# A change to a kernel

A Trainium2 kernel in raw Bass for eight cores. Each change is traced through the code before it is run; then its result is given, and at the end why.

## The inputs

From the reference program:

~~~python
kernel_name = 'mk_seq_preln_d1_jaxref_1024_f6c294'
def setup_inputs(seed: int = 0):
    np.random.seed(seed)
    _w = jnp.asarray
    def _L0_attn_setup():
        import jax, jax.numpy as jnp
        import numpy as np
        B, S, D, G = (2, 2048, 1024, 8)
        key = jax.random.key(seed)
        ks = jax.random.split(key, 7)
        w = 0.02
        return {'hidden_states': jax.random.normal(ks[0], (B, S, D), jnp.float32), 'Wq': jax.random.normal(ks[1], (D, D), jnp.float32) * w, 'bq': jax.random.normal(ks[2], (D,), jnp.float32) * w, 'Wk': jax.random.normal(ks[3], (D, D), jnp.float32) * w, 'bk': jax.random.normal(ks[4], (D,), jnp.float32) * w, 'Wv': jax.random.normal(ks[5], (D, D), jnp.float32) * w, 'bv': jax.random.normal(ks[6], (D,), jnp.float32) * w}
    _L0_attn_in = _L0_attn_setup()
    def _L0_ffn_setup():
        import jax, jax.numpy as jnp
        import numpy as np
        DIM = 1024
        def _reference_tuple_inner(x, W_r, W_k, W_v, mu_r, mu_k):
            B, T, C = x.shape
            x_prev = jnp.concatenate([jnp.zeros((B, 1, C), x.dtype), x[:, :-1, :]], axis=1)
            xr = mu_r * x + (1.0 - mu_r) * x_prev
            xk = mu_k * x + (1.0 - mu_k) * x_prev
            r = jax.nn.sigmoid(jnp.einsum('btc,dc->btd', xr, W_r))
            k = jnp.einsum('btc,dc->btd', xk, W_k)
            k_act = jnp.square(jax.nn.relu(k))
            out = r * jnp.einsum('btc,dc->btd', k_act, W_v)
            new_state = x[:, -1, :]
            return (out, new_state)
        key = jax.random.key(seed)
        ks = jax.random.split(key, 6)
        B, T, C = (8, 2048, DIM)
        x = jax.random.normal(ks[0], (B, T, C), dtype=jnp.float32)
        s = 1.0 / np.sqrt(C)
        W_r = jax.random.uniform(ks[1], (C, C), jnp.float32, -s, s)
        W_k = jax.random.uniform(ks[2], (C, C), jnp.float32, -s, s)
        W_v = jax.random.uniform(ks[3], (C, C), jnp.float32, -s, s)
        mu_r = jax.random.uniform(ks[4], (C,), jnp.float32)
        mu_k = jax.random.uniform(ks[5], (C,), jnp.float32)
        return {'x': x, 'W_r': W_r, 'W_k': W_k, 'W_v': W_v, 'mu_r': mu_r, 'mu_k': mu_k}
    _L0_ffn_in = _L0_ffn_setup()
    _d = {
        "L0_attn_hidden_states": _L0_attn_in["hidden_states"],
        "L0_attn_Wq": _L0_attn_in["Wq"],
        "L0_attn_bq": _L0_attn_in["bq"],
        "L0_attn_Wk": _L0_attn_in["Wk"],
        "L0_attn_bk": _L0_attn_in["bk"],
        "L0_attn_Wv": _L0_attn_in["Wv"],
        "L0_attn_bv": _L0_attn_in["bv"],
        "L0_ffn_W_r": _L0_ffn_in["W_r"],
        "L0_ffn_W_k": _L0_ffn_in["W_k"],
        "L0_ffn_W_v": _L0_ffn_in["W_v"],
        "L0_ffn_mu_r": _L0_ffn_in["mu_r"],
        "L0_ffn_mu_k": _L0_ffn_in["mu_k"],
    }
    _x0 = _d["L0_attn_hidden_states"]
    _d["L0_attn_hidden_states"] = jax.random.normal(jax.random.fold_in(jax.random.key(seed), 1), (4, 4096, 1024), dtype=_x0.dtype)
    del _x0
    return _d
~~~

## The kernel

This version passes the check below. Parts that the changes do not touch are left out, as marked.

~~~python
import numpy as np
import ml_dtypes
import concourse.bass as bass
import concourse.mybir as mybir
from concourse.bass_utils import run_bass_kernel_spmd
F32 = mybir.dt.float32
BF16 = mybir.dt.bfloat16
I32 = mybir.dt.int32
AF = mybir.ActivationFunctionType
OP = mybir.AluOpType
AX = mybir.AxisListType
D = 1024
T = 4096
NH = 8
EPS = 1e-5
W = 228
NSL = 9
NQ = W * NSL
GW = NH * W
NBLK = 4
KPB = 8
SEGS = NBLK * NSL
NIT = SEGS * KPB
NB = NIT // 4
LAG = 10
# ... lines 26 to 62 stand in the diff
    nc = bass.Bass("TRN2", target_bir_lowering=False)
    x_h = nc.dram_tensor("x", [T, D], F32, kind="ExternalInput")
    wq_h = nc.dram_tensor("wq", [256, 4096], F32, kind="ExternalInput")
    wk_h = nc.dram_tensor("wk", [256, 4096], F32, kind="ExternalInput")
# ... lines 67 to 69 left out
    bv_h = nc.dram_tensor("bvrow", [1, D], F32, kind="ExternalInput")
    ident_h = nc.dram_tensor("ident", [128, 128], BF16, kind="ExternalInput")
    identf_h = nc.dram_tensor("identf", [128, 128], F32, kind="ExternalInput")
    out_h = nc.dram_tensor("out", [2048, D], F32, kind="ExternalOutput")
    qd = nc.dram_tensor("qd", [128, NH * NQ], BF16)
    ctxd = nc.dram_tensor("ctxd", [128, NSL * GW], F32)
    wfd = [nc.dram_tensor("wfd%d" % i, [D, D], BF16) for i in range(3)]
    x_rows = x_h.ap()
    def at(name, cols, dt, off):
        return nc.alloc_sbuf_tensor_at(name, [128, cols], dt, offset=off)
    c0 = [BASE]
    def const(name, cols, dt):
        size = cols * (2 if dt == BF16 else 4)
        t = at(name, cols, dt, c0[0])
        c0[0] += (size + 31) // 32 * 32
        assert c0[0] <= KV0
# ... lines 86 to 93 stand in the diff
    veps = const("veps", 4, F32)
    rstd = const("rstd", 4, F32)
    nbias = const("nbias", 4, F32)
    mhalf = const("mhalf", 1, F32)
    epsb = const("epsb", 1, F32)
    fr = const("fr", 32, F32)
    frs = const("frs", 32, F32)
    frp = const("frp", 32, F32)
    expo = const("expo", 32, F32)
    bnd = const("bnd", 32, F32)
    xq4 = const("xq4", 8 * 16, BF16)
    flag = const("flag", 8, I32)
# ... lines 106 to 108 left out
    vN = [at("vN%d" % i, KPB * D, BF16, KV0 + 32768 * i + 16384) for i in range(2)]
    wk = at("wk", 8 * D, BF16, WK0)
    wv = at("wv", 8 * D, BF16, WV0)
    wq = at("wq", 8 * D, BF16, KV0 + 49152)
# ... lines 113 to 125 stand in the diff
    gram = [at("gram%d" % i, D, BF16, A0 + 16384 + 2048 * i) for i in range(2)]
    gsq = [at("gsq%d" % i, D, F32, A0 + 24576 + 4096 * i) for i in range(2)]
# ... lines 128 to 138 stand in the diff
    xn2 = [at("xn2_%d" % i, D, BF16, XN0 + 2048 * i) for i in range(2)]
    xT = [at("xT%d" % i, 2048, BF16, o) for i, o in enumerate((KV0 + 24576, EG0 + 8192))]
    pT = [at("pT%d" % i, 2048, BF16, o) for i, o in enumerate((KV0 + 28672, EG0 + 12288))]
    kact = [at("kact%d" % i, 2048, BF16, EG0 + 16384 + 4096 * i) for i in range(2)]
# ... lines 143 to 147 left out
    ps = nc.alloc_psum_tensor("ps", [128, 4096], F32)
    def bank(i, n=512):
        return ps[:, i * 512:i * 512 + n]
# ... lines 151 to 156 left out
    def psap(off, dims):
        return bass.AP(ps, off, [[4096, 128]] + dims)
    def sem(name):
        return nc.alloc_semaphore("k_" + name)
    d_cst, d_bv, d_mini = sem("d_cst"), sem("d_bv"), sem("d_mini")
    d_xs = [sem("d_xs%d" % i) for i in range(8)]
    d_w = [sem("d_w%d" % i) for i in range(6)]
    d_x = [sem("d_x%d" % i) for i in range(2)]
    d_tr = [sem("d_tr%d" % i) for i in range(2)]
    d_qe = [sem("d_qe%d" % i) for i in range(8)]
# ... lines 167 to 173 stand in the diff
    d_xl = [sem("d_xl%d" % i) for i in range(7)]
    d_out = [sem("d_out%d" % i) for i in range(6)]
# ... lines 176 to 182 stand in the diff
    s_d1, s_d2, s_dn, s_ln, s_rc = sem("d1"), sem("d2"), sem("den"), sem("ln"), sem("recip")
    s_pr, s_ea, s_ed = sem("prob"), sem("evact"), sem("evdve")
    s_ct, s_x1, s_nb, s_nm, s_t2, s_te = (sem("cturn"), sem("x1"), sem("nbias"), sem("norm2"),
                                          sem("turn2"), sem("turn2ev"))
# ... lines 187 to 206 stand in the diff
            stats_at[p], root_at[p + 1], norm_at[p + 2] = [4 * c + 2 * half], [4 * c + 2 * half], [4 * c + 2 * half]
    tiles = ["H"] + list(range(16))
    row0 = {t: (0 if t == "H" else 1 + 128 * t) for t in tiles}
# ... lines 210 to 218 left out
    def fbank_free(e, kind, c, i):
        n = f_at[kind, c, i]
        if n >= 5:
            k2, c2, i2 = fseq[n - 5]
            if k2 == "K":
                e.wait_ge(s_rl, c2 * 8 + i2 + 1)
            elif k2 == "R":
                e.wait_ge(s_sg, c2 * 4 + i2 + 1)
# ... lines 227 to 234 stand in the diff
    def pe_program(e):
        def begin(key):
            u = use[key]
            if u >= 2:
                e.wait_ge(s_dr, u - 1)
            return 2 * (u % 2)
        def turn(t):
# ... lines 242 to 249 left out
            r.then_inc(s_fill, 1)
# ... lines 251 to 254 left out
        def inputs_ready(c):
            if c < 2:
                e.wait_ge(s_dr, use["T", 4 * c + 3] + 1)
            else:
                e.wait_ge(d_tr[c % 2], 64 * (c // 2))
        def unit(kind, c, i, b):
            x = xnT[c % 2]
# ... lines 262 to 274 stand in the diff
                for cj in range(8):
                    r = e.matmul(bank(b), w[:, cj * D + i * 128:cj * D + i * 128 + 128],
                                 x[:, cj * 512:cj * 512 + 512], start=(cj == 0), stop=(cj == 7))
            return r
        def pair(kind, c, p):
            b = begin((kind, c, p))
            inputs_ready(c)
            unit(kind, c, 2 * p, b).then_inc(s_half, 1)
            unit(kind, c, 2 * p + 1, b + 1).then_inc(s_fill, 1)
        def mini_queries():
            b = begin(("QM",))
            e.wait_ge(s_dr, use["T", 8] + 1)
# ... lines 287 to 292 left out
            r.then_inc(s_fill, 1)
# ... lines 294 to 304 left out
        def gram_squares(a):
# ... lines 306 to 312 left out
            r.then_inc(s_fill, 1)
        def sum_squares():
            b = begin(("O",))
            e.wait_ge(s_fr, 4)
            e.matmul(bank(b, 32), ones[:], fr[:], start=True, stop=True).then_inc(s_fill, 1)
        for key in start:
# ... lines 319 to 327 left out
                mini_queries()
            else:
                pair(*key)
# ... lines 331 to 363 stand in the diff
            r.then_inc(s_cx, 1)
        for n in range(NIT):
            m = n - LAG
# ... lines 367 to 374 left out
                ctx(m, 0)
                ctx(m, 1)
            else:
# ... lines 378 to 388 stand in the diff
                e.wait_ge(d_ci[i % 3], 32 * (i // 3 + 1))
# ... lines 390 to 396 stand in the diff
        def turn2(t):
            i = order[t]
# ... lines 399 to 414 left out
        def r_u(c, i):
            b, cp, tt, dh = fbank("R", c, i), c % 2, i // 2, i % 2
# ... lines 417 to 424 left out
        def v_u(c, i):
            b, cp, tt, dh = fbank("V", c, i), c % 2, i // 2, i % 2
# ... lines 427 to 430 left out
            for dj in range(8):
                r = e.matmul(bank(b), kact[cp][:, dj * 256 + tt * 128:dj * 256 + tt * 128 + 128],
                             wvT[:, dj * D + dh * 512:dj * D + dh * 512 + 512], start=(dj == 0), stop=(dj == 7))
            r.then_inc(s_vu, 1)
        for j in range(LAG):
# ... lines 436 to 441 stand in the diff
                ctx_turn(0)
            if j == 7:
# ... lines 444 to 461 left out
    def act_program(e):
        def cast(k):
            w = (wk, wq, wv)[k // 2]
            e.wait_ge(d_w[k], 16)
            e.activation(ap(w, 4 * D + (k % 2) * 512, [[D, 4], [1, 512]]),
                         ap(stage[k], 4 * 512, [[512, 4], [1, 512]]), AF.Copy).then_inc(s_wa, 1)
        def drain_of(key):
            u = use[key]
            e.wait_ge(s_fill, u + 1)
            return 2 * (u % 2)
# ... lines 472 to 481 stand in the diff
                    e.wait_ge(s_qc, i + 1)
                return e.activation(qse[i][:], bank(b), AF.Identity, bias=cvec[:, i:i + 1])
            if c == 3 or i >= 2:
                e.wait_ge(d_qt[i % 2], 16 * (4 * (c - 2) + i // 2))
            return e.activation(qst[i % 2][:], bank(b), AF.Identity, bias=cvec[:, i:i + 1])
        def pair_evict(kind, c, p):
            b = 2 * (use[kind, c, p] % 2)
            e.wait_ge(s_half, pair_no[kind, c, p] + 1)
            r = unit_evict(kind, c, 2 * p, b)
            if kind == "Q":
# ... lines 492 to 498 stand in the diff
        e.wait_ge(d_cst, 48)
        for key in start:
            if key[0] == "T":
                b, t = drain_of(key), key[1]
                if t == 8:
                    e.activation(xq4[:], bank16(b)[:, 0:128], AF.Copy).then_inc(s_dr, 1)
                else:
                    e.activation(ap(xnT[t // 4], (t % 4) * 128, [[512, 8], [1, 128]]), bank16(b)[:, 0:1024],
                                 AF.Copy).then_inc(s_dr, 1)
            elif key[0] == "G":
                b = drain_of(key)
                e.activation(gram[key[1]][:], ps[:, b * 512:b * 512 + 1024], AF.Copy).then_inc(s_dr, 1)
            elif key[0] == "GG":
                b = drain_of(key)
                e.activation(gsq[key[1]][:], ps[:, b * 512:b * 512 + 1024], AF.Square).then_inc(s_dr, 1)
            elif key[0] == "O":
                b = drain_of(key)
                e.activation(frs[:], bank(b, 32), AF.Copy).then_inc(s_dr, 1)
            elif key[0] == "QM":
                b = drain_of(key)
# ... lines 519 to 521 left out
                r.then_inc(s_dr, 1)
            else:
                pair_evict(*key)
            if key in cast_after:
# ... lines 526 to 534 stand in the diff
                    e.wait_ge(s_wd, 6)
# ... lines 536 to 546 stand in the diff
            def recip(b):
                e.wait_ge(s_ln, b + 1)
                if b >= 2:
                    e.wait_ge(s_pr, 2 * (b - 2) + 2)
                e.activation(rr[b % 2][:], den[b % 2][:], AF.Exp, scale=-1.0).then_inc(s_rc, 1)
            def evacuate(s):
                e.wait_ge(s_cx, 2 * (KPB * s + KPB - 1) + 1)
                if 0 < s <= NSL:
# ... lines 555 to 561 stand in the diff
                e.activation(veps[:, 0:2], ap(mv, 2 * (t % 4) + 1, [[2, 2]]), AF.Ln,
                             bias=epsb[:, 0:1]).then_inc(s_lv, 1)
                e.wait_ge(s_lv, k + 1)
                e.activation(rstd[:, t % 4:t % 4 + 2], veps[:, 0:2], AF.Exp, scale=-0.5).then_inc(s_ra, 1)
            for n in range(NIT + 1):
                m, b, j = n - LAG, n // 4, n % 4
                if n >= NIT:
                    if n == NIT:
# ... lines 570 to 588 stand in the diff
        e.wait_ge(s_flag, 1)
        over = e.alloc_register("over_scalar")
        e.reg_load(over, flag[0:1, 0:1])
# ... lines 592 to 595 left out
        def norm2(t):
            i = order[t]
            sl = i % 4
# ... lines 599 to 601 left out
            e.activation(xn2[i % 2][:], x1[xslot[t]][:], AF.Identity,
                         bias=nbias[:, sl:sl + 1], scale=rstd[:, sl:sl + 1]).then_inc(s_nm, 1)
        def turn2_evict(t):
            i = order[t]
            e.wait_ge(s_t2, i + 1)
            if t == "H":
                e.activation(ap(pT[0], 0, [[256, 8]]), cols16(2)[:, :, 0], AF.Identity,
                             scale=cvec[:, 32:33]).then_inc(s_te, 1)
# ... lines 610 to 637 left out
        def sigm(c, i):
            tt, dh = i // 2, i % 2
# ... lines 640 to 666 left out
    def dve_program(e):
        def stats(src, n, rows=128):
            sl = n % 4
# ... lines 670 to 673 left out
        def aggr(n, sl, rows=128):
            s4 = n % 4
            e.bn_aggr(mv[0:rows, sl * 2:sl * 2 + 2], bn12[0:rows, s4 * 12:s4 * 12 + 12]).then_inc(s_mv, 1)
        def norm(dst, src, sl, rows=128):
            e.tensor_scalar(dst[0:rows, :], src[0:rows, :], mv[0:rows, sl * 2:sl * 2 + 1],
                            rstd[0:rows, sl:sl + 1], op0=OP.subtract, op1=OP.mult).then_inc(s_xn, 1)
# ... lines 680 to 690 left out
        def first_norm(t):
            e.wait_ge(s_rs, t + 1)
            if t >= 2:
                e.wait_ge(s_dr, use["T", t - 2] + 1)
            norm(xn[t % 2], xs[t], t % 4)
# ... lines 696 to 702 stand in the diff
        for t in range(4):
            if t + 1 < 4:
# ... lines 705 to 717 left out
        e.wait_ge(s_dr, use["T", 6] + 1)
        norm(xn[0], xt[0], 0, 16)
        cast(1)
        cast(2)
        e.wait_ge(d_cst, 48)
# ... lines 723 to 735 stand in the diff
            else:
                e.wait_ge(s_dr, use["Q", 0, i // 2] + 1)
            e.tensor_copy(ap(qsl, i * W, [[GW, 2], [1, W]]), ap(qse[i], 0, [[W, 2], [1, W]])).then_inc(s_qc, 1)
# ... lines 739 to 744 left out
        for a in range(2):
            e.wait_ge(s_dr, use["GG", a] + 1)
            e.tensor_reduce(fr[:, 8 * a:8 * a + 8], ap(gsq[a], 0, [[128, 8], [1, 128]]), axis=AX.X,
                            op=OP.add).then_inc(s_fr, 1)
        e.wait_ge(s_pw, 1)
        e.scalar_tensor_tensor(bnd[:, 0:16], frp[:, 0:16], 32.0, frp[:, 16:32],
                               op0=OP.mult, op1=OP.add).then_inc(s_fr, 1)
        e.wait_ge(s_fr, 5)
        e.tensor_tensor(bnd[:, 16:24], bnd[:, 0:8], bnd[:, 8:16], op=OP.mult).then_inc(s_fr, 1)
        e.wait_ge(s_fr, 6)
        e.tensor_reduce(bnd[:, 24:25], bnd[:, 16:24], axis=AX.X, op=OP.max).then_inc(s_fr, 1)
        e.wait_ge(s_fr, 7)
        e.tensor_scalar(flag[:, 0:1], bnd[:, 24:25], SCORE_LIMIT, None, op0=OP.is_gt).then_inc(s_flag, 1)
# ... lines 758 to 764 stand in the diff
                                op=OP.max).then_inc(s_gd, 1)
                e.wait_ge(s_gd, 2 * n + 1)
                e.tensor_tensor(both, both, ap(mtree, 0, [[0, 4], [0, 2], [1, W]]),
                                op=OP.subtract).then_inc(s_gd, 1)
# ... lines 769 to 788 stand in the diff
                e.wait_ge(s_rc, b + 1)
                e.tensor_tensor(dst, dst, ap(rr[b % 2], h * 2 * W, [[W, 2], [0, 8], [1, W]]),
                                op=OP.mult).then_inc(s_pr, 1)
            def evacuate(s):
                e.wait_ge(s_cx, 2 * (KPB * s + KPB - 1) + 2)
                if 0 < s <= NSL:
# ... lines 795 to 801 stand in the diff
                    stats(xt[k], t + k + 1)
                    if t >= 12:
# ... lines 804 to 811 left out
            for n in range(NIT + 7):
                b, j = n // 4, n % 4
                if safe and n < NIT:
# ... lines 815 to 823 stand in the diff
                    pair_stats(t)
                for t in norm_at.get(n, []):
# ... lines 826 to 831 stand in the diff
        over = e.alloc_register("over_vector")
        e.reg_load(over, flag[0:1, 0:1])
# ... lines 834 to 837 left out
        def add2(t):
# ... lines 839 to 842 left out
            e.tensor_tensor(xx[:], ps[:, 0:1024], xx[:], op=OP.add).then_inc(s_x1, 1)
# ... lines 844 to 848 left out
        def nbias2(t):
            i = order[t]
            sl = i % 4
# ... lines 852 to 879 left out
        def v_out(c, i):
            tt, dh, t = i // 2, i % 2, 2 * c + i // 2
# ... lines 882 to 884 left out
            if t >= 1:
                e.wait_ge(s_fin, 2 * (t - 1) + dh + 1)
            e.tensor_tensor(ft[dh][:], bank(fbank("V", c, i)), rsb[tt][:, dh * 512:(dh + 1) * 512],
                            op=OP.mult).then_inc(s_ml, 1)
            if dh == 1:
                xx = x1[xslot[t]]
                e.wait_ge(s_ml, n)
                e.tensor_tensor(xx[:, 0:512], xx[:, 0:512], ft[0][:], op=OP.add).then_inc(s_fin, 1)
                e.wait_ge(s_ml, n + 1)
                e.tensor_tensor(xx[:, 512:1024], xx[:, 512:1024], ft[1][:], op=OP.add).then_inc(s_fin, 1)
        add2("H")
        add2(0)
        add2(1)
# ... lines 898 to 904 stand in the diff
        add2(2)
        add2(3)
# ... lines 907 to 919 left out
    def pool_program(e):
        def rstd_of(k, n, sl, rows=128):
            e.wait_ge(s_mv, n + 1)
            e.tensor_scalar(veps[0:rows, sl:sl + 1], mv[0:rows, sl * 2 + 1:sl * 2 + 2], EPS, None,
                            op0=OP.add).then_inc(s_ve, 1)
# ... lines 925 to 951 stand in the diff
            add_ctx(s)
            if s < NSL + 12:
                wi, r4 = (s - NSL) // 4, (s - NSL) % 4
# ... lines 955 to 958 left out
    def sp_program(e):
# ... lines 960 to 965 left out
        def load_x(t):
            if t >= 10:
                e.wait_ge(s_xn, t)
            e.dma_start(xt[t % 2][:], x_rows[t * 128:(t + 1) * 128, :]).then_inc(d_x[t % 2], 16)
        def turn_x(t):
# ... lines 971 to 981 stand in the diff
            src = qse[i] if c < 2 else qst[i % 2]
            e.dma_start(bass.AP(qd, i * NQ + c * 512, [[NH * NQ, 128], [1, 512]]),
                        src[:]).then_inc(d_qe[i] if c < 2 else d_qt[i % 2], 16)
        def load_q(s):
            sl = s % NSL
            if s < NSL:
# ... lines 988 to 991 left out
                else:
                    for k in range(2):
                        e.wait_ge(d_qt[k], 64 * (c - 1))
# ... lines 995 to 1010 stand in the diff
            n0 = min(128, (s0 + 1) * W - r0)
            for r, n, k in ((r0, n0, 0), (r0 + n0, 128 - n0, n0)):
# ... lines 1013 to 1018 left out
            e.dma_start(x1[xslot[t]][:], x_rows[r0:r0 + 128, :]).then_inc(d_xl[i % 7], 16)
        def load_wf(wi, dst):
            e.wait_ge(d_wf[wi], 64)
            e.dma_start(ap(dst, 0, [[D, 8], [1, D]]),
                        wfd[wi].ap().rearrange("(cj p) d -> p cj d", p=128)).then_inc(d_fl[wi], 16)
# ... lines 1024 to 1026 left out
        for dst, src in ((cvec, cvec_h), (ident, ident_h), (identf, identf_h)):
            e.dma_start(dst[:], src.ap()).then_inc(d_cst, 16)
# ... lines 1029 to 1031 left out
        for t in range(4, 8):
            e.dma_start(xs[t][:], x_rows[t * 128:(t + 1) * 128, :]).then_inc(d_xs[t], 16)
        e.dma_start(xt[0][0:16, :], x_rows[2048:2064, :]).then_inc(d_mini, 16)
# ... lines 1035 to 1041 stand in the diff
            for i in range(8):
# ... lines 1043 to 1049 stand in the diff
                turn_x(t)
                turn_x(t + 1)
                if t + 2 < 32:
# ... lines 1053 to 1073 stand in the diff
            load_tile(t)
        e.wait_ge(s_cx, 2 * NIT)
        for t in (4, 5):
# ... lines 1077 to 1102 left out
def _in_maps(inputs):
# ... lines 1104 to 1123 left out
    for c in range(8):
        bi, half = c // 2, c % 2
# ... lines 1126 to 1132 left out
def kernel(**inputs):
# ... lines 1134 to 1137 left out
    for c in range(8):
        bi, half = c // 2, c % 2
        out[bi, half * 2048:(half + 1) * 2048] = np.asarray(res.results[c]["out"])
    return out
~~~

## The check

Each version is built for the chip and then run in the instruction-level simulator with its race detector on. The run must end, and the outputs must be finite and agree with the reference within bounds. A version can fail by a data race, a semaphore race, a deadlock, NaN or inf, wrong values, a read of memory that it has not written, or a refusal by the build. The simulator fills memory that was never written with NaN and refuses most reads of bytes that still belong to an earlier tile. The race detector takes semaphore waits and drains, with what follows from them, as order. Queue order serves between TensorE's matmuls and transposes, except in the row-tile case below; on another engine it does not order a compute instruction's write after an earlier compute instruction's read, whatever the distance. It also counts as data races, when nothing orders them, two engines on one PSUM bank and 32-partition quadrant, reads included; two matmuls from different row tiles of one tiling mode into one bank and quadrant; and two Pool instructions in which different Q7 cores both read or both write the same 16 partitions, the cores being counted from each operand's start partition. A wait on an engine's compute instruction covers its earlier compute instructions. Most reads of SBUF or PSUM bytes last written under another tensor's name are refused, padding included.

## Change 1, to the kernel above

~~~diff
--- before.py
+++ after.py
@@ -26,37 +26,37 @@
 RING = 6
 SCORE_LIMIT = 60.0 * 32.0
 BASE = 16512
-CONST_BYTES = 4096
+CONST_BYTES = 2368
 KV0 = BASE + CONST_BYTES
 WK0 = KV0 + 65536
 WV0 = WK0 + 16384
 XNT0 = WV0 + 16384
 XN0 = XNT0 + 16384
 XT0 = XN0 + 4096
-QST0 = XT0 + 8192
-BVZ0 = QST0 + 2048
-A0 = BVZ0 + 2048
+BVB0 = XT0 + 8192
+A0 = BVB0 + 4096
 QSL0 = A0
 RR0 = QSL0 + 7296
 DEN0 = RR0 + 3648
 D10 = DEN0 + 7296
 CXO0 = D10 + 7296
-EG0 = CXO0 + 7296
+C670 = CXO0 + 5472
+EG0 = C670 + 3648
 MT0 = EG0 + 43776
 assert MT0 + 912 <= 229376
 def unit_plan():
     after = {}
-    early = [("V", c, p) for c in (0, 1) for p in range(4)]
-    early += [("Q", c, p) for c in (2, 3) for p in range(4)]
-    early += [("K", c, p) for c in (2, 3) for p in range(4)]
-    early += [("V", c, p) for c in (2, 3) for p in range(4)]
+    early = [("V", c, i) for c in (0, 1) for i in range(8)]
+    early += [("Q", c, i) for c in (2, 3) for i in range(8)]
+    early += [("K", c, i) for c in (2, 3) for i in range(8)]
+    early += [("V", c, i) for c in (2, 3) for i in range(8)]
     for n, u in enumerate(early):
-        after[2 * n + 1] = u
+        after[n] = u
     for blk in (1, 2):
         c0 = 2 * blk + 2
-        late = [(kind, c, p) for kind in "KV" for c in (c0, c0 + 1) for p in range(4)]
+        late = [(kind, c, i) for kind in "KV" for c in (c0, c0 + 1) for i in range(8)]
         for n, u in enumerate(late):
-            after[72 * blk + 4 * n + 1] = u
+            after[72 * blk + 4 * (n // 2) + 1 + n % 2] = u
     return after
 PREP = {2: (2, 8), 3: (14, 19), 4: (56, 60), 5: (66, 78), 6: (123, 129), 7: (139, 147)}
 def build_nc():
@@ -86,8 +86,6 @@
         return t
     ident = const("identsb", 128, BF16)
     identf = const("identfsb", 128, F32)
-    ones = const("onesb", 128, F32)
-    oneb = const("onebf", 128, BF16)
     cvec = const("cvecsb", 40, F32)
     bn12 = const("bn12", 4 * 12, F32)
     mv = const("mv", 4 * 2, F32)
@@ -113,13 +111,14 @@
     xnT = [at("xnT%d" % i, 8 * 512, BF16, XNT0 + 8192 * i) for i in range(2)]
     xn = [at("xn%d" % i, D, BF16, XN0 + 2048 * i) for i in range(2)]
     xt = [at("xt%d" % i, D, F32, XT0 + 4096 * i) for i in range(2)]
-    qst = [at("qst%d" % i, 512, BF16, QST0 + 1024 * i) for i in range(2)]
-    bvz = at("bvz", D, BF16, BVZ0)
+    qst = [at("qst%d" % i, 512, BF16, KV0 + 32768 + 14336 + 1024 * i) for i in range(2)]
+    bvb = at("bvb", D, F32, BVB0)
     qsl = at("qsl", 2 * GW, BF16, QSL0)
     rr = [at("rr%d" % i, 4 * W, BF16, RR0 + 1824 * i) for i in range(2)]
     den = [at("den%d" % i, 4 * W, F32, DEN0 + 3648 * i) for i in range(2)]
     d1 = at("d1", 16 * W, BF16, D10)
-    cxo = at("cxo", GW, F32, CXO0)
+    cxo = at("cxo", 6 * W, F32, CXO0)
+    c67 = [at("c67_%d" % i, 2 * W, F32, C670 + 1824 * i) for i in range(2)]
     eg = [at("eg%d" % i, 2 * GW, BF16, EG0 + 7296 * i) for i in range(RING)]
     mtree = at("mtree", W, F32, MT0)
     xs = [at("xs%d" % i, D, F32, A0 + 4096 * i) for i in range(8)]
@@ -128,11 +127,11 @@
     stage = [at("stage%d" % i, 8 * 512, F32, o) for i, o in enumerate(
         (EG0, EG0 + 16384, KV0 + 32768, KV0 + 16384, EG0, EG0 + 16384))]
     qse = [at("qse%d" % i, 512, BF16, EG0 + 32768 + 1024 * i) for i in range(8)]
-    bvhi = at("bvhi", D, BF16, EG0 + 40960)
+    ones = at("ones", 128, F32, EG0 + 43008)
     wkT = at("wkTs", 8 * D, BF16, WK0)
     wrT = at("wrTs", 8 * D, BF16, WV0)
     wvT = at("wvTs", 8 * D, BF16, KV0)
-    x1o = [KV0 + 16384, KV0 + 20480, XT0, XT0 + 4096, EG0, EG0 + 4096, QST0]
+    x1o = [KV0 + 16384, KV0 + 20480, XT0, XT0 + 4096, EG0, EG0 + 4096, BVB0]
     x1 = [at("x1_%d" % i, D, F32, o) for i, o in enumerate(x1o)]
     cxi = [at("cxi%d" % i, D, F32, XNT0 + 4096 * i) for i in range(3)]
     diff = at("diff", 2048, BF16, XNT0 + 12288)
@@ -167,7 +166,7 @@
     d_qt = [sem("d_qt%d" % i) for i in range(2)]
     d_qm = sem("d_qm")
     d_ql = [sem("d_ql%d" % i) for i in range(2)]
-    d_cx, d_ca = sem("d_cx"), sem("d_ca")
+    d_cx, d_ca, d_c7, d_a7 = sem("d_cx"), sem("d_ca"), sem("d_c7"), sem("d_a7")
     d_wf = [sem("d_wf%d" % i) for i in range(3)]
     d_fl = [sem("d_fl%d" % i) for i in range(3)]
     d_ci = [sem("d_ci%d" % i) for i in range(3)]
@@ -176,7 +175,9 @@
     s_one, s_bn, s_mv, s_ve, s_rs = sem("ones"), sem("bn"), sem("mv"), sem("veps"), sem("rstd")
     s_xn, s_wd, s_wa = sem("xn"), sem("wcastd"), sem("wcasta")
     s_lv, s_ra = sem("lnvar"), sem("rstda")
-    s_bz, s_fr, s_pw, s_flag = sem("bvz"), sem("fr"), sem("pow"), sem("flag")
+    s_fr, s_pw, s_flag = sem("fr"), sem("pow"), sem("flag")
+    s_sf, s_ex, s_uf, s_ua, s_uv = (sem("scores"), sem("exps"), sem("unitfilled"), sem("unitact"), sem("unitdve"))
+    s_67 = sem("sum67")
     s_fill, s_dr, s_half = sem("filled"), sem("drained"), sem("halffilled")
     s_qh, s_qc = sem("queryhalf"), sem("querycopy")
     s_cx, s_gd = sem("ctx"), sem("guard")
@@ -187,20 +188,31 @@
     s_df, s_mk, s_mr = sem("diff"), sem("mixk"), sem("mixr")
     s_ku, s_ru, s_vu = sem("kunit"), sem("runit"), sem("vunit")
     s_rl, s_sq, s_sg, s_ml, s_fin = sem("relu"), sem("square"), sem("sigm"), sem("mul"), sem("fin")
-    start = [("T", t) for t in range(4)] + [("K", 0, 0), ("K", 0, 1)] + [("T", t) for t in range(4, 9)]
-    start += [("K", 1, 0), ("K", 1, 1), ("K", 0, 2), ("K", 0, 3), ("K", 1, 2), ("K", 1, 3), ("G", 0)]
+    start = [("T", t) for t in range(4)] + [("K", 0, 0), ("K", 0, 1)] + [("T", t) for t in range(4, 8)]
+    start += [("K", 1, 0), ("K", 1, 1), ("K", 0, 2), ("T", 8), ("K", 0, 3), ("K", 1, 2), ("K", 1, 3), ("G", 0)]
     start += [("Q", 0, p) for p in range(4)] + [("G", 1), ("QM",), ("Q", 1, 0), ("GG", 0), ("GG", 1)]
     start += [("Q", 1, 1), ("O",), ("Q", 1, 2), ("Q", 1, 3)]
     after = unit_plan()
-    stream = list(start)
-    for n in range(NIT):
-        stream += [("S", n, 0), ("S", n, 1)] + ([after[n]] if n in after else [])
-    use = {key: u for u, key in enumerate(stream)}
-    pair_no = {key: k for k, key in enumerate(key for key in stream if key[0] in "KQV" and len(key) == 3)}
-    last_of_chunk = {}
-    for key in stream:
-        if key[0] in "KQV" and len(key) == 3:
-            last_of_chunk[key[1]] = use[key]
+    use = {key: u for u, key in enumerate(start)}
+    pair_no = {key: k for k, key in enumerate(key for key in start if key[0] in "KQ" and len(key) == 3)}
+    burst_at = {4 * b + 11: b for b in range(NB)}
+    ustream = []
+    for n in range(NIT + LAG):
+        if n in burst_at:
+            ustream.append(("B", burst_at[n]))
+        if n in after:
+            ustream.append(after[n])
+    uidx = {key: u for u, key in enumerate(ustream)}
+    by_act = {key: k for k, key in enumerate(key for key in ustream if key[0] != "V")}
+    by_dve = {key: k for k, key in enumerate(key for key in ustream if key[0] == "V")}
+    def bank4_free(e, key):
+        u = uidx[key]
+        if u:
+            last = ustream[u - 1]
+            if last[0] == "V":
+                e.wait_ge(s_uv, by_dve[last] + 1)
+            else:
+                e.wait_ge(s_ua, by_act[last] + 1)
     norm_at, stats_at, root_at = {}, {}, {}
     for c, pair in PREP.items():
         for half, p in enumerate(pair):
@@ -227,8 +239,10 @@
             else:
                 e.wait_ge(s_ml, c2 * 4 + i2 + 1)
         elif n == 0:
-            e.wait_ge(s_dr, len(stream))
-        elif n <= 2:
+            e.wait_ge(s_ex, 2 * NIT)
+        elif n == 1:
+            e.wait_ge(s_ua, len(by_act))
+        elif n <= 3:
             e.wait_ge(s_ea, SEGS)
         else:
             e.wait_ge(s_ed, SEGS)
@@ -262,13 +276,10 @@
             if kind == "V":
                 tt, dh = i // 2, i % 2
                 cast_done(2, dh)
-                if c == 0 and i == 0:
-                    e.wait_ge(s_bz, 4)
-                e.matmul(bank(b), oneb[:], bvz[:, dh * 512:dh * 512 + 512], start=True, stop=False)
                 for cj in range(8):
                     r = e.matmul(bank(b), x[:, cj * 512 + tt * 128:cj * 512 + tt * 128 + 128],
                                  wv[:, cj * D + dh * 512:cj * D + dh * 512 + 512],
-                                 start=False, stop=(cj == 7))
+                                 start=(cj == 0), stop=(cj == 7))
             else:
                 w = wk if kind == "K" else wq
                 cast_done(0 if kind == "K" else 1, i // 4)
@@ -331,33 +342,58 @@
         def scores(n, hf):
             s, kk = n // KPB, n % KPB
             blk = s // NSL
-            b = begin(("S", n, hf))
+            b = 2 * hf
+            if n:
+                e.wait_ge(s_ex, 2 * n - 1 + hf)
+            else:
+                e.wait_ge(s_dr, len(start) - (hf + len(start) + 1) % 2)
             if hf == 0 and kk == 0:
                 if s < 2:
                     e.wait_ge(s_qc, 8)
                 else:
                     e.wait_ge(d_ql[s % 2], 16 * (s // 2))
                 if s % NSL == 0:
-                    e.wait_ge(s_dr, use["K", 2 * blk + 1, 3] + 1)
+                    if blk == 0:
+                        e.wait_ge(s_dr, use["K", 1, 3] + 1)
+                    else:
+                        e.wait_ge(s_ua, by_act["K", 2 * blk + 1, 7] + 1)
             for g in range(hf * 4, hf * 4 + 4):
                 o = (b + (g % 4) // 2) * 512 + (g % 2) * W
                 r = e.matmul(ps[:, o:o + W], kT[blk % 2][:, g * 1024 + kk * 128:g * 1024 + kk * 128 + 128],
                              qsl[:, (s % 2) * GW + g * W:(s % 2) * GW + (g + 1) * W], start=True, stop=True)
-            r.then_inc(s_fill, 1)
+            r.then_inc(s_sf, 1)
+        def unit_now(kind, c, i):
+            bank4_free(e, (kind, c, i))
+            inputs_ready(c)
+            unit(kind, c, i, 4).then_inc(s_uf, 1)
+        def burst(b):
+            e.wait_ge(s_pr, 2 * b + 2)
+            if b // 2 % NSL == 0:
+                e.wait_ge(s_uv, by_dve["V", 2 * (b // 2 // NSL) + b % 2, 7] + 1)
+            bank4_free(e, ("B", b))
+            for g in (6, 7):
+                for m in range(4 * b, 4 * b + 4):
+                    kk, half = m % KPB, (m // KPB // NSL) % 2
+                    src = eg[(m // 2) % RING]
+                    o = 2048 + (g - 6) * W
+                    r = e.matmul(ps[:, o:o + W], vN[half][:, kk * D + g * 128:kk * D + g * 128 + 128],
+                                 src[:, (m % 2) * GW + g * W:(m % 2) * GW + (g + 1) * W],
+                                 start=(g == 6 and m % 4 == 0), stop=(g == 7 and m % 4 == 3))
+            r.then_inc(s_uf, 1)
         def ctx(m, hf):
             s, kk = m // KPB, m % KPB
             blk = s // NSL
             src = eg[(m // 2) % RING]
             e.wait_ge(s_pr, m // 2 + 1)
             if s % NSL == 0 and hf == 0:
-                e.wait_ge(s_dr, use["V", 2 * blk + kk // 4, kk % 4] + 1)
+                e.wait_ge(s_uv, by_dve["V", 2 * blk + kk // 4, 2 * (kk % 4) + 1] + 1)
             if kk == 0 and s:
                 if hf == 0:
                     e.wait_ge(s_ea, s)
                 else:
                     e.wait_ge(s_ed, s)
-            for g in range(hf * 4, hf * 4 + 4):
-                o = 2048 + (g // 2) * 512 + (g % 2) * W
+            for g in (range(4), range(4, 6))[hf]:
+                o = 2560 + (g // 2) * 512 + (g % 2) * W
                 r = e.matmul(ps[:, o:o + W], vN[blk % 2][:, kk * D + g * 128:kk * D + g * 128 + 128],
                              src[:, (m % 2) * GW + g * W:(m % 2) * GW + (g + 1) * W],
                              start=(kk == 0 and g % 2 == 0), stop=(kk == KPB - 1 and g % 2 == 1))
@@ -378,11 +414,13 @@
                 scores(n, 0)
                 if m >= 0:
                     ctx(m, 0)
+                if n in burst_at:
+                    burst(burst_at[n])
                 scores(n, 1)
                 if m >= 0:
                     ctx(m, 1)
             if n in after:
-                pair(*after[n])
+                unit_now(*after[n])
         def ctx_turn(t):
             i = order[t]
             for p in range(2):
@@ -390,7 +428,7 @@
             if i:
                 e.wait_ge(s_x1, i)
             else:
-                e.wait_ge(s_dr, len(stream))
+                e.wait_ge(s_ex, 2 * NIT)
             for g in range(8):
                 r = e.transpose(ps[:, g * 128:(g + 1) * 128], cxi[i % 3][:, g * 128:(g + 1) * 128], identf[:])
             r.then_inc(s_ct, 1)
@@ -436,6 +474,10 @@
             m = NIT - LAG + j
             ctx(m, 0)
             ctx(m, 1)
+            if j == 3:
+                burst(NB - 2)
+            if j == 8:
+                burst(NB - 1)
             if j == 1:
                 ctx_turn("H")
             if j == 4:
@@ -472,10 +514,10 @@
         def unit_evict(kind, c, i, b):
             if kind == "K":
                 h, o = (c // 2) % 2, i * 1024 + (c % 2) * 512
+                if (c, i) == (2, 7):
+                    for k in range(2):
+                        e.wait_ge(d_qt[k], 128)
                 return e.activation(kT[h][:, o:o + 512], bank(b), AF.Identity, bias=cvec[:, 8 + i:9 + i])
-            if kind == "V":
-                h, o = (c // 2) % 2, ((c % 2) * 4 + i // 2) * D + (i % 2) * 512
-                return e.activation(vN[h][:, o:o + 512], bank(b), AF.Copy)
             if c < 2:
                 if c == 1:
                     e.wait_ge(d_qe[i], 16)
@@ -492,7 +534,7 @@
                 r.then_inc(s_qh, 1)
             drain_of((kind, c, p))
             unit_evict(kind, c, 2 * p + 1, b + 1).then_inc(s_dr, 1)
-        cast_after = {("T", 3): 0, ("T", 8): 1, ("K", 0, 3): 2, ("K", 1, 3): 3, ("Q", 0, 1): 4, ("Q", 0, 3): 5}
+        cast_after = {("T", 3): 0, ("K", 1, 0): 1, ("K", 0, 3): 2, ("K", 1, 3): 3, ("Q", 0, 1): 4, ("Q", 0, 3): 5}
         e.wait_ge(s_one, 2)
         e.activation(warm[:, 0:1], epsb[:], AF.Exp)
         e.activation(warm[:, 1:2], epsb[:], AF.Ln)
@@ -526,9 +568,8 @@
                 cast(cast_after[key])
         def attention(safe):
             def exps(n, hf):
-                u = use["S", n, hf]
                 o = (n % 2) * GW + hf * 4 * W
-                e.wait_ge(s_fill, u + 1)
+                e.wait_ge(s_sf, 2 * n + hf + 1)
                 if safe:
                     e.wait_ge(s_gd, 2 * n + 2)
                 if n == 0:
@@ -536,11 +577,11 @@
                 elif n == 8:
                     for i in range(8):
                         e.wait_ge(d_qe[i], 32)
-                    e.wait_ge(s_bz, 4)
                 if n >= 2 * RING:
                     e.wait_ge(s_cx, 2 * (n - 2 * RING) + 2)
-                e.activation(eg[(n // 2) % RING][:, o:o + 4 * W], psap((u % 2) * 1024, [[512, 2], [1, 2 * W]]),
-                             AF.Exp, scale=1.0 / 32.0).then_inc(s_dr, 1)
+                    e.wait_ge(s_uf, uidx["B", n // 4 - 3] + 1)
+                e.activation(eg[(n // 2) % RING][:, o:o + 4 * W], psap(hf * 1024, [[512, 2], [1, 2 * W]]),
+                             AF.Exp, scale=1.0 / 32.0).then_inc(s_ex, 1)
             def log_den(b):
                 e.wait_ge(s_dn, b + 1)
                 e.activation(den[b % 2][:], den[b % 2][:], AF.Ln).then_inc(s_ln, 1)
@@ -555,7 +596,21 @@
                     e.wait_ge(d_cx, 16 * s)
                 elif s:
                     e.wait_ge(d_ca, 16 * (s - NSL))
-                e.activation(cxo[:, 0:4 * W], psap(2048, [[512, 2], [1, 2 * W]]), AF.Copy).then_inc(s_ea, 1)
+                e.activation(cxo[:, 0:4 * W], psap(2560, [[512, 2], [1, 2 * W]]), AF.Copy).then_inc(s_ea, 1)
+            def bank4(key):
+                e.wait_ge(s_uf, uidx[key] + 1)
+                if key[0] != "B":
+                    unit_evict(*key, 4).then_inc(s_ua, 1)
+                    return
+                s, second = key[1] // 2, key[1] % 2
+                if second == 0:
+                    if s:
+                        e.wait_ge(s_67, s)
+                elif 0 < s <= NSL:
+                    e.wait_ge(d_c7, 16 * s)
+                elif s:
+                    e.wait_ge(d_a7, 16 * (s - NSL))
+                e.activation(c67[(s + second) % 2][:], bank(4, 2 * W), AF.Copy).then_inc(s_ua, 1)
             def roots(t):
                 k = (t - 8) // 2
                 e.wait_ge(s_mv, t + 3)
@@ -570,19 +625,21 @@
                         evacuate(SEGS - 2)
                         log_den(NB - 1)
                         recip(NB - 1)
+                        bank4(("B", NB - 2))
+                        bank4(("B", NB - 1))
                     continue
                 if m >= 0 and m % KPB == KPB - 1:
                     evacuate(m // KPB)
                 exps(n, 0)
-                if j == 2 and b >= 1 and n - 1 not in after:
+                if j == 2 and b >= 1:
                     recip(b - 1)
+                if n in burst_at:
+                    bank4(("B", burst_at[n]))
                 exps(n, 1)
                 if j == 1 and b >= 1:
                     log_den(b - 1)
-                    if n in after:
-                        recip(b - 1)
-                if n in after:
-                    pair_evict(*after[n])
+                if n in after and after[n][0] != "V":
+                    bank4(after[n])
                 for t in root_at.get(n, []):
                     roots(t)
             evacuate(SEGS - 1)
@@ -696,7 +753,6 @@
         e.memset(mhalf[:], -0.5).then_inc(s_one, 1)
         e.memset(epsb[:], EPS).then_inc(s_one, 1)
         e.memset(ones[:], 1.0).then_inc(s_one, 1)
-        e.memset(oneb[:], 1.0).then_inc(s_one, 1)
         e.memset(expo[:, 0:16], 0.125).then_inc(s_one, 1)
         e.memset(expo[:, 16:32], 0.5).then_inc(s_one, 1)
         first_stats(0)
@@ -723,13 +779,6 @@
         e.tensor_tensor(fr[:, 16:24], cvec[:, 8:16], cvec[:, 8:16], op=OP.mult).then_inc(s_fr, 1)
         e.tensor_tensor(fr[:, 24:32], cvec[:, 0:8], cvec[:, 0:8], op=OP.mult).then_inc(s_fr, 1)
         cast(3)
-        e.wait_ge(d_bv, 16)
-        e.tensor_copy(bvhi[:], xt[1][:]).then_inc(s_bz, 1)
-        e.wait_ge(s_bz, 1)
-        e.tensor_tensor(xt[1][:], xt[1][:], bvhi[:], op=OP.subtract).then_inc(s_bz, 1)
-        e.tensor_scalar(bvz[:], bvhi[:], identf[:, 0:1], None, op0=OP.mult).then_inc(s_bz, 1)
-        e.wait_ge(s_bz, 3)
-        e.scalar_tensor_tensor(bvz[:], xt[1][:], identf[:, 1:2], bvz[:], op0=OP.mult, op1=OP.add).then_inc(s_bz, 1)
         def copy_query(i):
             if i % 2 == 0:
                 e.wait_ge(s_qh, i // 2 + 1)
@@ -758,7 +807,7 @@
         def attention(safe):
             def guard(n):
                 both = psap(0, [[512, 4], [W, 2], [1, W]])
-                e.wait_ge(s_fill, use["S", n, 1] + 1)
+                e.wait_ge(s_sf, 2 * n + 2)
                 if n:
                     e.wait_ge(s_gd, 2 * n)
                 e.tensor_reduce(mtree[:], psap(0, [[1, W], [512, 4], [W, 2]]), axis=AX.XY,
@@ -769,20 +818,30 @@
             def sum1(b, h):
                 q = 2 * b + h
                 src = eg[q % RING]
-                e.wait_ge(s_dr, use["S", 2 * q + 1, 1] + 1)
+                e.wait_ge(s_ex, 4 * q + 4)
                 if b:
                     e.wait_ge(s_dn, b)
                 e.tensor_tensor(d1[:, h * 8 * W:(h + 1) * 8 * W], ap(src, 0, [[GW, 2], [1, 4 * W]]),
                                 ap(src, 4 * W, [[GW, 2], [1, 4 * W]]), op=OP.add).then_inc(s_d1, 1)
-            def sum23(b):
+            def sum2(b):
                 e.wait_ge(s_d1, 2 * b + 2)
                 e.tensor_tensor(ap(d1, 0, [[4 * W, 4], [1, 2 * W]]), ap(d1, 0, [[4 * W, 4], [1, 2 * W]]),
                                 ap(d1, 2 * W, [[4 * W, 4], [1, 2 * W]]), op=OP.add).then_inc(s_d2, 1)
+            def sum3(b):
                 e.wait_ge(s_d2, b + 1)
                 if b >= 2:
                     e.wait_ge(s_rc, b - 1)
                 e.tensor_tensor(den[b % 2][:], ap(d1, 0, [[4 * W, 4], [1, W]]),
                                 ap(d1, W, [[4 * W, 4], [1, W]]), op=OP.add).then_inc(s_dn, 1)
+            def values(n):
+                if n in after and after[n][0] == "V":
+                    kind, c, i = after[n]
+                    h, o, dh = (c // 2) % 2, ((c % 2) * 4 + i // 2) * D + (i % 2) * 512, i % 2
+                    if n == 0:
+                        e.wait_ge(d_bv, 16)
+                    e.wait_ge(s_uf, uidx[after[n]] + 1)
+                    e.tensor_tensor(vN[h][:, o:o + 512], bank(4), bvb[:, dh * 512:dh * 512 + 512],
+                                    op=OP.add).then_inc(s_uv, 1)
             def scale(b, h):
                 q = 2 * b + h
                 dst = ap(eg[q % RING], 0, [[GW, 2], [W, 8], [1, W]])
@@ -795,7 +854,7 @@
                     e.wait_ge(d_cx, 16 * s)
                 elif s:
                     e.wait_ge(d_ca, 16 * (s - NSL))
-                e.tensor_copy(cxo[:, 4 * W:8 * W], psap(3072, [[512, 2], [1, 2 * W]])).then_inc(s_ed, 1)
+                e.tensor_copy(cxo[:, 4 * W:6 * W], bank(7, 2 * W)).then_inc(s_ed, 1)
             def pair_stats(t):
                 for k in range(2):
                     e.wait_ge(d_x[k], 16 * ((t - 8) // 2 + 1))
@@ -815,9 +874,13 @@
                     guard(n)
                 if j == 0 and 1 <= b <= NB:
                     sum1(b - 1, 1)
-                    sum23(b - 1)
+                    values(n - 1)
+                    sum2(b - 1)
+                    sum3(b - 1)
                 if j == 0 and (n + 1 - LAG) % KPB == KPB - 1 and n + 1 >= LAG and n <= NIT:
                     evacuate((n + 1 - LAG) // KPB)
+                if j == 1:
+                    values(n - 1)
                 if j == 0 and b >= 2 and b - 2 < NB:
                     scale(b - 2, 1)
                 for t in stats_at.get(n, []):
@@ -826,6 +889,9 @@
                     pair_norm(t)
                 if j == 2 and b < NB:
                     sum1(b, 0)
+                    values(n - 1)
+                if j == 3:
+                    values(n - 1)
                 if j == 2 and 1 <= b <= NB:
                     scale(b - 1, 0)
         e.wait_ge(s_flag, 1)
@@ -898,7 +964,7 @@
         nbias2("H")
         e.wait_ge(s_cx, 2 * NIT)
         e.wait_ge(d_ca, 16 * (SEGS - 1 - NSL))
-        e.tensor_copy(cxo[:, 4 * W:8 * W], psap(3072, [[512, 2], [1, 2 * W]])).then_inc(s_ed, 1)
+        e.tensor_copy(cxo[:, 4 * W:6 * W], bank(7, 2 * W)).then_inc(s_ed, 1)
         nbias2(0)
         nbias2(1)
         mix(0)
@@ -925,27 +991,40 @@
             e.wait_ge(s_ve, k + 1)
             e.tensor_tensor(rstd[0:rows, sl:sl + 1], veps[0:rows, sl:sl + 1], mhalf[0:rows, 0:1],
                             op=OP.pow).then_inc(s_rs, 1)
-        e.wait_ge(s_one, 6)
+        e.wait_ge(s_one, 5)
         for t in range(8):
             rstd_of(t, t, t % 4)
         rstd_of(8, 8, 0, 16)
+        e.wait_ge(s_dr, use["O",] + 1)
+        e.tensor_tensor(frp[:], frs[:], expo[:], op=OP.pow).then_inc(s_pw, 1)
         e.wait_ge(s_dr, use["QM",] + 1)
         with nc.allow_non_contiguous_dma(reason="eight bytes a head, once"):
             e.dma_start(bass.AP(qd, 2048, [[NH * NQ, 128], [NQ, 8], [1, 4]]),
                         ap(qsm, 0, [[4, 8], [1, 4]])).then_inc(d_qm, 16)
-        e.wait_ge(s_dr, use["O",] + 1)
-        e.tensor_tensor(frp[:], frs[:], expo[:], op=OP.pow).then_inc(s_pw, 1)
+        def add_67(s):
+            e.wait_ge(s_ua, by_act["B", 2 * s + 1] + 1)
+            e.tensor_tensor(c67[s % 2][:], c67[s % 2][:], c67[1 - s % 2][:], op=OP.add).then_inc(s_67, 1)
         def add_ctx(s):
             sl = s % NSL
+            e.wait_ge(s_67, s + 1)
+            if s == NSL:
+                e.wait_ge(d_c7, 16 * NSL)
+            else:
+                e.wait_ge(d_a7, 16 * (s - NSL))
+            e.dma_start(bass.AP(ctxd, sl * GW + 6 * W, [[NSL * GW, 128], [1, 2 * W]]), c67[s % 2][:],
+                        accum_op=OP.add).then_inc(d_a7, 16)
             e.wait_ge(s_ea, s + 1)
             e.wait_ge(s_ed, s + 1)
             if s == NSL:
                 e.wait_ge(d_cx, 16 * NSL)
             else:
                 e.wait_ge(d_ca, 16 * (s - NSL))
-            e.dma_start(bass.AP(ctxd, sl * GW, [[NSL * GW, 128], [1, GW]]), cxo[:],
+            e.dma_start(bass.AP(ctxd, sl * GW, [[NSL * GW, 128], [1, 6 * W]]), cxo[:],
                         accum_op=OP.add).then_inc(d_ca, 16)
+        for s in range(NSL):
+            add_67(s)
         for s in range(NSL, SEGS):
+            add_67(s)
             if s == SEGS - 1:
                 for i in range(3):
                     rstd_of(9 + i, 33 + i, i % 4)
@@ -971,11 +1050,13 @@
             c = t // 4
             e.wait_ge(s_xn, t + 2)
             if t % 4 == 0:
-                e.wait_ge(s_fill, last_of_chunk[c - 2] + 1)
+                e.wait_ge(s_uf, uidx["V", c - 2, 7] + 1)
             e.dma_start_transpose(ap(xnT[c % 2], (t % 4) * 128, [[512, 8], [1, 128]]),
                                   xn[t % 2][:]).then_inc(d_tr[c % 2], 16)
         def store_q(c, i):
-            if i % 2 == 0:
+            if c >= 2:
+                e.wait_ge(s_ua, by_act["Q", c, i] + 1)
+            elif i % 2 == 0:
                 e.wait_ge(s_qh, 4 * c + i // 2 + 1)
             else:
                 e.wait_ge(s_dr, use["Q", c, i // 2] + 1)
@@ -995,16 +1076,21 @@
                 if s == NSL - 1:
                     e.wait_ge(d_qm, 16)
             if s >= 2:
-                e.wait_ge(s_fill, use["S", KPB * (s - 2) + KPB - 1, 1] + 1)
+                e.wait_ge(s_sf, 2 * KPB * (s - 1))
             e.dma_start(qsl[:, (s % 2) * GW:(s % 2) * GW + GW], bass.AP(qd, sl * W, [[NH * NQ, 128], [NQ, 8], [1, W]])
                         ).then_inc(d_ql[s % 2], 16)
+        def store_67(s):
+            e.wait_ge(s_67, s + 1)
+            e.dma_start(bass.AP(ctxd, s * GW + 6 * W, [[NSL * GW, 128], [1, 2 * W]]),
+                        c67[s % 2][:]).then_inc(d_c7, 16)
         def store_ctx(s):
             e.wait_ge(s_ea, s + 1)
             e.wait_ge(s_ed, s + 1)
-            e.dma_start(bass.AP(ctxd, s * GW, [[NSL * GW, 128], [1, GW]]), cxo[:]).then_inc(d_cx, 16)
+            e.dma_start(bass.AP(ctxd, s * GW, [[NSL * GW, 128], [1, 6 * W]]), cxo[:]).then_inc(d_cx, 16)
         def load_tile(t):
             i, r0 = order[t], row0[t]
-            e.wait_ge(d_ca, 16 * (SEGS - 2 * NSL + min(NSL - 1, (r0 + 127) // W) + 1))
+            for d in (d_ca, d_a7):
+                e.wait_ge(d, 16 * (SEGS - 2 * NSL + min(NSL - 1, (r0 + 127) // W) + 1))
             if i >= 3:
                 e.wait_ge(s_ct, i - 2)
             s0 = r0 // W
@@ -1035,7 +1121,7 @@
         load_half(1)
         load_half(2)
         load_half(3)
-        e.dma_start(xt[1][:], bass.AP(bv_h, 0, [[0, 128], [1, D]])).then_inc(d_bv, 16)
+        e.dma_start(bvb[:], bass.AP(bv_h, 0, [[0, 128], [1, D]])).then_inc(d_bv, 16)
         load_half(4)
         load_half(5)
         for c in range(2):
@@ -1043,7 +1129,6 @@
                 store_q(c, i)
         e.wait_ge(s_xn, 9)
         load_x(8)
-        e.wait_ge(s_bz, 4)
         load_x(9)
         for n in range(NIT):
             for t in norm_at.get(n, []):
@@ -1053,21 +1138,23 @@
                     load_x(t + 2)
                     load_x(t + 3)
             if n in after and after[n][0] == "Q":
-                for i in (0, 1):
-                    store_q(after[n][1], 2 * after[n][2] + i)
+                store_q(*after[n][1:])
             s = n // KPB
             if n % KPB == KPB - 1 and s + 2 < SEGS:
                 load_q(s + 2)
             m = n - LAG
+            if n % KPB == 0 and 2 <= n // KPB < NSL + 2:
+                store_67(n // KPB - 2)
             if m >= 0 and m % KPB == KPB - 1 and m // KPB < NSL:
                 store_ctx(m // KPB)
             if n == 224:
                 load_wf(0, wkT)
                 load_wf(1, wrT)
-                e.wait_ge(s_fill, use["S", 215, 1] + 1)
+                e.wait_ge(s_sf, 2 * 216)
                 load_wf(2, wvT)
             if n == 258:
                 e.wait_ge(s_cx, 2 * 216)
+                e.wait_ge(s_uf, uidx["B", 53] + 1)
                 for t in ("H", 0, 1):
                     load_tile(t)
         for t in (2, 3):
~~~

### Trace

**Step 1. The diff, hunk by hunk.**
- Layout: `CONST_BYTES` 4096 to 2368; `QST0`/`BVZ0` replaced by `BVB0`; `cxo` shrinks to 6W; `C670` is added.
- `unit_plan`: single units instead of pairs, `after[n] = u`.
- Tensors: `oneb`, `bvz`, `bvhi` go; `bvb`, `c67` come; `qst` moves into the kT[1] tail; `ones` moves into the eg[5] area.
- Semaphores: `d_c7`, `d_a7`, `s_sf`, `s_ex`, `s_uf`, `s_ua`, `s_uv`, `s_67`; `s_bz` goes.
- Stream: `use` covers `start` only; `ustream` orders bursts and units on bank 4.
- PE: the V bias matmul goes; scores use fixed banks 0-3; `unit_now`, `burst`; ctx uses banks 5-7.
- ACT: exps, `bank4`, the kT wait; `recip` placement.
- DVE: `values`, split sums, bank 7 evacuation.
- Pool and SP: `add_67`, `store_67`, 6W stores, new waits.

**Step 2. Does SBUF fit?** KV0 = 16512 + 2368 = 18880, WK0 = 84416, WV0 = 100800, XNT0 = 117184, XN0 = 133568, XT0 = 137664, BVB0 = 145856, A0 = 149952. RR0 = 157248, DEN0 = 160896, D10 = 168192, CXO0 = 175488, C670 = 180960, EG0 = 184608, MT0 = 228384, end 229296. The limit in the kernel's assert is 229376, so 80 bytes remain under it. The printed constants from `identsb` to `flag` add to 2240 bytes; lines 106 to 108 are left out, so the last 128 bytes cannot be added up here.

**Step 3. Are the moved buffers free?** `ones` lies at EG0+43008..43520 inside eg[5] (36480..43776). Its reader is `sum_squares`; ACT waits on O's `s_fill` before any exps, and eg[5] is first written at n = 10. `qst` lies in columns 7168..8191 of kT[1], which the K units with i = 7 write first at (2,7). There `e.wait_ge(d_qt[k], 128)` covers all eight stores per slot (2 chunks x 4). `c67[0]` overlaps gsq1 (178624..182720), but its first write follows `s_pr >= 2`, a DVE instruction later than the `gsq` reduces. `bvb` is loaded by DMA and `values(0)` waits `d_bv`.

**Step 4. Start stream and bank handover.** `start` has 31 keys: 6 + 4 + 3 + 1 + 3 + 1 + 4 + 2 + 1 + 2 + 1 + 1 + 2. For n = 0, hf = 0 waits `s_dr >= 31` (u = 30 used bank 0), and hf = 1 waits 30 (u = 29 used bank 2). Both agree with `2 * (u % 2)`. K(0,2) needs cast 1, which ACT now runs after K(1,0); that is earlier in ACT order than K(0,2). Five `s_one` memsets remain for Pool's `wait_ge(s_one, 5)`.

**Step 5. PSUM groups.** ctx g 0-3 goes to banks 5 and 6, read by ACT; g 4-5 goes to bank 7, read by DVE. In `burst`, only g = 6, m%4 = 0 has `start`. By the PSUM page of the Trainium skill that clears the whole bank's written-bits for the quadrants touched, so the first g = 7 matmul overwrites. Bank 4's users wait for their predecessor through `bank4_free`.

**Step 6. Unit order by hand.** `early` begins with V c=0 i=0..7, then V c=1 i=0..7. With `after[n] = u`: V(0,0) at n = 0, V(0,7) at n = 7, V(1,0) at n = 8, V(1,7) at n = 15. Q(2,0) follows at n = 16. `burst_at = {4*b+11: b}` puts B0 at 11, B1 at 15, B2 at 19. `ustream` appends the burst before the unit of the same n, so it reads ... V(1,6), B1, V(1,7), ... .

**Step 7. Does each burst wait for values already issued?** B0 at n = 11 waits `by_dve["V", 0, 7] + 1` = 8; V(0,7) was issued at n = 7, which closes. For B1, `b // 2 % NSL` is 0, and `2 * (b // 2 // NSL) + b % 2` is 1, so the line `e.wait_ge(s_uv, by_dve["V", 1, 7] + 1)` waits for 16. Which instructions has PE issued by then? The printed branch at n = 15 runs `scores(15, 0)`, `ctx(5, 0)`, `burst(1)`, `scores(15, 1)`, `ctx(5, 1)`, and only then `if n in after: unit_now(*after[n])`, which issues V(1,7).

So at `burst(1)` the units V(0,0)..V(1,6) are issued, 15 of them. `s_uv` is incremented only by `values`, once per V unit, and for V(1,7) only after `e.wait_ge(s_uf, uidx[after[n]] + 1)`. That `s_uf` value needs V(1,7)'s matmul, which stands behind the blocked PE wait. `s_uv` therefore stops at 15 while PE waits for 16.

**Step 8. Can something else release it?** Lines 367 to 374, which open the other branch of the PE loop, are left out. They are unchanged and cannot name `burst`, a new function. Were n = 15 in that branch, `burst(1)` would never be issued, and ACT's `bank4(("B", 1))` would wait for an `s_uf` count that falls short, because V(1,7), the next to add to it, waits in `bank4_free` for B1's `s_ua`. Either way the run stops. In the printed branch the other engines follow: ACT's `bank4` for B1 waits `s_uf`, exps at later n wait `s_sf`, and DVE waits in `values(15)`.

**Step 9. Later blocks and remaining places.** Block 1's values V(2..3) are at n = 48..63 and bursts 18, 19 at n = 83, 87, so only the first block is too tight. Its ctx is looser: ctx(7) at n = 17 needs V(1,7) from n = 15. `s_67` pairing is sound: B(2s+2) rewrites `c67[(s+1)%2]` only after `s_67 >= s+1`, and B(2s+1) waits for the store of segment s-1. The last bursts, NB-2 and NB-1, are placed at j = 3 and j = 8 of the tail, matching keys 291 and 295.

**Step 10. Forecast.** No race or unwritten read was found before n = 15. The wait in `burst(1)` needs an instruction later in the same PE queue, on every schedule and whatever the data, so the expected end is a hang in the first segment of attention. The unseen constants could only make the build refuse through `assert c0[0] <= KV0`, and the printed sum leaves room, so that is the weaker possibility.

Verdict before the run: it deadlocks (chance of passing: 3 in 100).

### Result

The version deadlocked.

~~~text
DeadlockException: Deadlock detected!
simulate(): machine quiescent with 5 timeline(s) still parked — deadlock:
  Core 0: PE waits for DVE, DVE waits for ACT, ACT waits for PE.
  The program has branches, so an instruction said to be still to come may never run.
  Core 0: PE is stuck at I-2084 (EventSemaphore, just before kernel.py:379): k_unitdve (Sem177) is 15 and must be >= 16. DVE I-21710 (TensorTensor, kernel.py:843) would add 1, but comes 4 instructions after I-21706, where DVE is stuck; 48 more instructions would add to it.
  Core 0: DVE is stuck at I-21706 (EventSemaphore, just before kernel.py:824): k_exps (Sem174) is 31 and must be >= 32. ACT I-14895 (Activation, kernel.py:583) would add 1, but comes 5 instructions after I-14890, where ACT is stuck; 544 more instructions would add to it.
  Core 0: ACT is stuck at I-14890 (EventSemaphore, just before kernel.py:613): k_unitfilled (Sem175) is 16 and must be >= 17. PE I-2093 (Matmult, kernel.py:379) would add 1, but comes 9 instructions after I-2084, where PE is stuck; 183 more instructions would add to it.
  Core 0: SP is stuck at I-251 (EventSemaphore, just before kernel.py:1080): k_scores (Sem173) is 31 and must be >= 32. PE I-2098 (Matmult, kernel.py:362) would add 1, but comes 14 instructions after I-2084, where PE is stuck; 544 more instructions would add to it.
  ... the rest is left out
~~~

## Trying a fix

Steps 6 and 7 found this fault. The PE line of the message is their `burst(1)`: `k_unitdve` is 15 and must be >= 16, and the missing increment is `values` for V(1,7), whose matmuls follow that wait in PE's queue. A repair must put V(1,7) before B1 in both `ustream` and PE order. A shift of burst 1 alone to n = 16 does so. Placed after both score halves, it also avoids `guard(n)` standing before `values(n - 1)`.

~~~diff
--- before.py
+++ after.py
@@ -196,5 +196,5 @@
     use = {key: u for u, key in enumerate(start)}
     pair_no = {key: k for k, key in enumerate(key for key in start if key[0] in "KQ" and len(key) == 3)}
-    burst_at = {4 * b + 11: b for b in range(NB)}
+    burst_at = {4 * b + 11 + (b == 1): b for b in range(NB)}
     ustream = []
     for n in range(NIT + LAG):
@@ -415,9 +415,9 @@
                 if m >= 0:
                     ctx(m, 0)
-                if n in burst_at:
-                    burst(burst_at[n])
                 scores(n, 1)
                 if m >= 0:
                     ctx(m, 1)
+            if n in burst_at:
+                burst(burst_at[n])
             if n in after:
                 unit_now(*after[n])
@@ -634,7 +634,7 @@
                 if j == 2 and b >= 1:
                     recip(b - 1)
+                exps(n, 1)
                 if n in burst_at:
                     bank4(("B", burst_at[n]))
-                exps(n, 1)
                 if j == 1 and b >= 1:
                     log_den(b - 1)
~~~

V(1,7) is issued at n = 15 and B1 at n = 16; `values(15)` needs only exps(15,1) and the filled unit, so `s_uv` reaches 16. `exps(16, 0)` waits for B1, but B1 needs no later exponent, and `scores(16, 1)` needs only exps(15,1). Bank 4 keeps the order of `ustream` on PE and ACT. The remaining risk is a race or a wrong value later in the 288 iterations or in left-out lines, which the hang hid. Chance of passing: 77 in 100.

The patched version passed the check.

The run confirms that the wait closes on the arm it took; it was not run on a chip. The patch cures the fault and keeps single units and bank 4 bursts. It gives up the place between the two score halves for every burst of the main loop (the last two, in the tail, had none), and burst 1 comes one iteration later. On DVE `guard(n)` still stands before `values(n - 1)`; what the move removes is the burst in front of the `scores(n, 1)` that `guard(n)` waits for. The shift and the moves were not tested apart, and the gain for the guarded arm is read from the code only.

## Why change 1 failed

The deciding rule is in the code and the message: an engine's queue blocked on a wait cannot reach the instruction that feeds it. Before the change the values came in pairs and no burst existed; the last pair of chunk 1 was issued at n = 15, and its first reader, `ctx(7, 0)`, stood two iterations later. The debugging-hangs page of the Trainium skill lists unsatisfiable semaphore waits as a cause of hangs, so a chip would hang too (not run).

The trace in hindsight. The forecast was right, and step 7 decided it.

Step 8 is false in "DVE waits in `values(15)`": DVE stands earlier, in `sum1(3, 1)`. It is also false in "exps at later n wait `s_sf`": ACT is parked in `bank4` at n = 15 and never reaches them. Step 9 is false in "matching keys 291 and 295": the tail's j = 8 is n = 296, and 295 would be j = 7. The last unit of all, V(7,7), is at n = 206, so bank 4's order is unharmed.

Step 8 speculated on left-out lines; the message puts PE in the printed branch. Step 2's uncounted 128 bytes are settled, since the version built.

The trace missed a second hang, in the guarded arm. At n = 11 `bank4_free` waits for `values(10)`, which DVE reaches only after `guard(11)`, and that waits for `scores(11, 1)`, behind the burst in the printed branch. The run got past n = 11, so it took the other arm. The patched version removes this hang by placing the burst after both score halves.

To carry over. When a unit stream is re-timed against consumers on the same in-order queue, compare each consumer's semaphore target with the number of producers issued before it, at every block; here the first block had the least slack. Do it for each arm of a branch: the guarded arm puts one more wait in front of the instruction that feeds the consumer.
